# A change to a kernel

A Trainium2 kernel in raw Bass. Each change is traced through the code before it is run; then its result is given, and at the end why.

## The inputs

From the reference program:

~~~python
kernel_name = 'mk_seq_postln_d2_jaxref_r8_aa3fa8'
~~~

The reference program's inputs, by name, type and shape:

~~~text
L0_attn_x: float32 [4, 512, 128]
L0_attn_W_dkv: float32 [128, 32]
L0_attn_W_uk: float32 [32, 512]
L0_attn_W_uv: float32 [32, 512]
L0_attn_W_dq: float32 [128, 64]
L0_attn_W_uq: float32 [64, 512]
L0_attn_W_qr: float32 [64, 256]
L0_attn_W_kr: float32 [128, 32]
L0_attn_W_out: float32 [512, 128]
L0_attn_idx_wq: float32 [128, 256]
L0_attn_idx_wk: float32 [128, 64]
L0_attn_idx_w: float32 [4]
L0_attn_raw_delta: float32 [16]
L0_ffn_input_ids: int32 [2, 64]
L0_ffn_gate_w: float32 [16, 128]
L0_ffn_gate_b: float32 [16]
L0_ffn_w13: float32 [16, 128, 128]
L0_ffn_w2: float32 [16, 128, 64]
L0_ffn_w13_s: float32 [128, 128]
L0_ffn_w2_s: float32 [128, 64]
L1_attn_in_proj_w: float32 [512, 128]
L1_attn_conv_w: float32 [256, 1, 4]
L1_attn_conv_b: float32 [256]
L1_attn_x_proj_w: float32 [40, 256]
L1_attn_dt_proj_w: float32 [256, 8]
L1_attn_dt_proj_b: float32 [256]
L1_attn_A_log: float32 [256, 16]
L1_attn_D: float32 [256]
L1_attn_out_proj_w: float32 [128, 256]
L1_ffn_wg: float32 [128, 8]
L1_ffn_W: float32 [8, 128, 128]
L1_ffn_b: float32 [8, 128]
~~~

## The kernel

This version passes the check below. Parts that the changes do not touch are left out, as marked.

~~~python
from contextlib import ExitStack, contextmanager
import numpy as np
import concourse.bass as bass
from concourse import mybir
F32 = mybir.dt.float32
F16 = mybir.dt.float16
BF16 = mybir.dt.bfloat16
U32 = mybir.dt.uint32
ALU = mybir.AluOpType
ACT = mybir.ActivationFunctionType
AX = mybir.AxisListType
B, L, D = 4, 512, 128
P = 128
NT = L // P
NH, DH, DR, DC, DQ = 8, 64, 32, 32, 64
HALF = DR // 2
# ... lines 17 to 19 left out
NCOL = P // 4
# ... lines 21 to 25 left out
DI, DS, DCONV, DTR = 256, 16, 4, 8
# ... lines 27 to 32 left out
    def __init__(self, sem, per, unit=1, first=0):
        self.sem, self.per, self.unit, self.first, self.k = sem, per, unit, first, 0
    def up(self):
        self.k = self.k % self.per + 1
        return self.unit
    def now(self, b):
        return self.at(b, self.k)
    def at(self, b, k):
        row, ahead = b if isinstance(b, tuple) else (b, 0)
        return row * (self.per * self.unit) + (self.first + k + ahead * self.per) * self.unit
# ... lines 43 to 46 left out
def build(nc, x, w128, w64, consts, setup_c, out, at128, at64, atc, ats):
    with ExitStack() as ctx:
        def sb(name, shape, dt=F32):
            return ctx.enter_context(nc.sbuf_tensor(name, shape, dt))
        def semaphore(name):
            return ctx.enter_context(nc.semaphore(name))
        def signal(name, per, unit=1, first=0):
            s = Signal(semaphore(name), per, unit, first)
            signals[name] = s
            return s
        signals = {}
        bank = [ctx.enter_context(nc.psum_tensor(f"bank{n}", [P, 512], F32)) for n in range(8)]
# ... lines 59 to 88 left out
        trig = sb("trig", [P, 2, 9, HALF])
# ... lines 90 to 104 left out
        tparts = sb("tparts", [P, NT, 3, 64], BF16)
        prev_c = sb("prev_c", [64, 3, DC])
# ... lines 107 to 111 left out
        idxT = sb("idxT", [P, NCOL], U32)
        idxh = sb("idxh", [P, NCOL], F16)
        q_e = sb("q_e", [P, 3, 256])
        kr_e = q_e[:, :, 0:NT * DR].rearrange("p s (n c) -> p s n c", n=NT)
        SR = sb("SR", [P, 8, 32])
        SRd = sb("SRd", [P, 8, 32])
        PR = sb("PR", [P, 8, 32])
        PT = sb("PT", [P, 8, 32])
# ... lines 120 to 138 stand in the diff
        PL = relu_s[:, 0:2, :].rearrange("p a (b c) -> p (a b) c", b=2)
        PLT1 = sb("PLT1", [TOPK, 4, P])
        PLT2 = sb("PLT2", [P, 4, P])
        ml = sb("ml", [P, NH])
        nml = sb("nml", [P, NH])
        ll = sb("ll", [P, NH])
        mj = sb("mj", [P, NH])
        dm = sb("dm", [P, 2, NH])
        em = sb("em", [P, 2, NH])
        den = sb("den", [P, 4, NH])
        fac = sb("fac", [P, 2, NH])
        OLT = sb("OLT", [P, 2, P])
        On = sb("On", [P, 2, NH, DC])
# ... lines 152 to 166 left out
        SG = sb("SG", [P, 2, L])
# ... lines 168 to 173 left out
        U = sb("U", [P, 2, L])
        XD = sb("XD", [DTR + 2 * DS, L])
        DEL = sb("DEL", [P, 2, L])
        DU = sb("DU", [P, 2, L])
# ... lines 178 to 180 left out
        BC = sb("BC", [P, ROWS_AHEAD, 2, L])
        hs = SG
# ... lines 183 to 185 left out
        ps1 = sb("ps1", [P, 3, NT])
        mk = sb("mk", [P, NT, NE2])
        mk_bf = sb("mk_bf", [P, NT, NE2], BF16)
# ... lines 189 to 195 stand in the diff
        scr = nc.dram_tensor("rows_bounce", [2, P, NH * 34], F32, kind="Internal").ap()
        comb_rows = nc.dram_tensor("comb_rows", [NE, L], F32, kind="Internal").ap()
        bc_rows = nc.dram_tensor("bc_rows", [2 * DS, L], F32, kind="Internal").ap()
        s_load = semaphore("weights_loaded")
        s_later = semaphore("later_weights_loaded")
        set_v = Signal(semaphore("setup_vector"), SET_VEC)
# ... lines 202 to 210 left out
        vec = signal("vector_step", PER["vec"])
        vec2 = signal("vector_step_rest", PER["vec2"])
        vec_k = signal("vector_step_keys", PER["vec_k"])
        act_s = signal("scalar_step", PER["act"])
        act_k = signal("scalar_step_keys", PER["act_k"])
        act2 = signal("scalar_step_rest", PER["act2"])
# ... lines 217 to 233 left out
        qT_sb = signal("qt_in_sbuf", NT + 1)
        idx_ok = signal("idx_columns_ready", NT)
        ib_ps = signal("idx_spread_in_psum", 8 * NT)
# ... lines 237 to 246 stand in the diff
        qt_ok = signal("query_columns_ready", NT)
        qbd_ok = signal("query_columns_spread", NT)
        psum_ok = signal("picked_prob_sums_ready", NT)
        pbd_ps = signal("picked_probs_spread_in_psum", NT)
        pbd_ok = signal("picked_probs_spread", NT)
        ro_ps = signal("picked_out_in_psum", NT)
# ... lines 253 to 360 left out
        def _(sp):
# ... lines 362 to 438 left out
        def _(pe):
            mm = pe.matmul
# ... lines 441 to 449 left out
            def merge_out(b, i):
                pe.wait_ge(oT_sb.sem, oT_sb.at(b, i + 1))
                for k in range(2):
                    m = mm(bank[4][:, 0:P], OT[:, k, :], WVO[:, k, :], start=(k == 0), stop=(k == 1))
                m.then_inc(at_ps.sem, at_ps.up())
            def keys(b):
# ... lines 456 to 460 left out
                yield
                pe.wait_ge(xt_sb.sem, xt_sb.at(b, 1))
# ... lines 463 to 468 stand in the diff
                pe.wait_ge(proj_sb.sem, proj_sb.at(b, 1))
                mm(bank[1][0:64, :], w("dq"), XT[:, :], start=True, stop=True).then_inc(proj_ps.sem, proj_ps.up())
                for i in range(NT):
                    mm(bank[0][:, i * 64:(i + 1) * 64], XT[:, i * P:(i + 1) * P], w("kv"), start=True, stop=True)
                for i in range(1, NT):
                    m = mm(bank[0][0:64, 256 + 32 * i:288 + 32 * i], XT[:, i * P - 64:i * P], w("kv")[:, 0:DC],
# ... lines 475 to 484 left out
            def tiles(b):
                for i in range(NT):
                    Wi, W0 = index_width(i), first_width(i)
                    c0 = 96 - W0
                    if i == 0:
                        pe.wait_ge(kt_sb.sem, kt_sb.at(b, 1))
# ... lines 491 to 496 stand in the diff
                                      start=True, stop=True).then_inc(ix_ps.sem, ix_ps.up())
                    pe.wait_ge(ix_relu.sem, ix_relu.at(b, 4 * i + 1))
                    mm(bank[0][:, :], CQ[:, i * P:(i + 1) * P], WQ[:, :, :].rearrange("p a c -> p (a c)"),
# ... lines 500 to 515 left out
                    def local_scores(g):
                        sc = [bank[2 + hh % 2][:, 256 * (hh // 2):256 * (hh // 2) + 224] for hh in range(4)]
                        for hh in range(4):
                            mm(sc[hh][:, c0:224], ident_bf[:, :], lmask_bf[:, min(i, 1), c0:224], start=(hh < 2), stop=False,
                               skip_group_check=True)
                        for hh in range(4):
                            h = 4 * g + hh
                            o = 64 * (h % 2)
                            if i == 0:
                                mm(sc[hh][:, 0:96], QAT[o:o + 64, h // 2, :], KT[o:o + 64, 0:96], start=False, stop=True,
                                   skip_group_check=True)
# ... lines 527 to 573 left out
                    def spread(r):
# ... lines 575 to 579 left out
                        for q in range(4):
                            t = 4 * r + q
                            m = mm(bank[r % 2][:, q * P:(q + 1) * P], idxh[:, t:t + 1].to_broadcast([P, P]),
                                   ident_h[:, :], start=True, stop=True)
                        m.then_inc(ib_ps.sem, ib_ps.up())
                    def pick(r):
                        c = r // 2
                        pe.wait_ge(oh_ok.sem, oh_ok.at(b, 8 * i + r + 1))
# ... lines 588 to 602 stand in the diff
                    spread(1)
                    local_rows(1)
                    yield
                    if i == 0:
                        pe.wait_ge(parts_ok.sem, parts_ok.at(b, 1))
                    for c in range(4):
                        pick(2 * c)
                        if c < 3:
                            spread(2 * c + 2)
                        pick(2 * c + 1)
# ... lines 613 to 628 stand in the diff
                    pe.wait_ge(pr_ok.sem, pr_ok.at(b, i + 1))
                    pe.sem_inc(hold_pe, 1)
                    of_bb = ident.rearrange("p (a b h) -> p b a h", a=4, b=4)
                    for xx in range(8):
                        for bb in range(4):
                            m = mm(bank[0][32 * bb:32 * bb + 32, 256 + 32 * xx:288 + 32 * xx], PR[:, xx, :], of_bb[:, bb, :, :],
                                   start=True, stop=True, skip_group_check=True)
# ... lines 636 to 638 left out
                    for t in range(NCOL):
                        xx, a = t // 4, t % 4
                        m = mm(bank[1][32 * a:32 * a + 32, 32 * xx:32 * xx + 32],
                               PBD[:, xx, a, :, :].rearrange("p b h -> p (b h)"), G[:, t, 0:DC], start=True, stop=True)
                    m.then_inc(ro_ps.sem, ro_ps.up())
# ... lines 644 to 660 left out
            def rest(b, alone=False):
# ... lines 662 to 685 left out
                for p in range(9):
# ... lines 687 to 693 left out
                    mm(bank[k0][0:rows, :], wg, XRT[:, :], start=True, stop=True).then_inc(ga_ps.sem, ga_ps.up())
# ... lines 695 to 792 left out
            pe.wait_ge(set_v.sem, SET_VEC)
# ... lines 794 to 796 left out
        def _(act):
            A = act.activation
            def softplus_logs(b, step, src, steps, done):
                A(steps[0], src, ACT.Abs).then_inc(step.sem, step.up())
                act.wait_ge(step.sem, step.at(b, step.k))
                A(steps[1], steps[0], ACT.Exp, scale=-1.0).then_inc(step.sem, step.up())
                act.wait_ge(step.sem, step.at(b, step.k))
                A(steps[2], steps[1], ACT.Ln, bias=one[:, :]).then_inc(done.sem, done.up())
            def keys(b):
                act.wait_ge(xt_ps.sem, xt_ps.at(b, 1))
                A(XT[:, :], bank[0][:, :], ACT.Copy).then_inc(xt_sb.sem, xt_sb.up())
                yield
                for k, dst in enumerate((KI[:, :], QI[:, 0, :], QI[:, 1, :], CQ[:, :])):
                    act.wait_ge(proj_ps.sem, proj_ps.at(b, k + 1))
                    src = bank[1][0:64, :] if k == 3 else bank[1 + k][:, :]
                    A(dst, src, ACT.Copy).then_inc(proj_sb.sem, proj_sb.up())
# ... lines 813 to 817 left out
                A(KT[:, :], bank[1][:, :], ACT.Copy).then_inc(kt_sb.sem, kt_sb.up())
                yield
            def tiles(b):
                for i in range(NT):
# ... lines 822 to 827 left out
                        A(relu_s[:, h, 0:Wi], bank[h][:, 0:Wi], ACT.Relu).then_inc(ix_relu.sem, ix_relu.up())
                    act.wait_ge(q_ps.sem, q_ps.at(b, i + 1))
                    if i >= 1:
# ... lines 831 to 836 stand in the diff
                        A(em[:, :, :], dm[:, :, :], ACT.Exp, scale=SCALE).then_inc(em_ok.sem, em_ok.up())
                    act.wait_ge(qT_ps.sem, qT_ps.at(b, 1 if i == 0 else i + 2))
                    A(QBT[:, :, :].rearrange("p a c -> p (a c)"), bank[2][:, :], ACT.Copy).then_inc(qT_sb.sem, qT_sb.up())
                    if i == 0:
                        act.wait_ge(qT_ps.sem, qT_ps.at(b, 2))
                        A(QAT[:, :, :].rearrange("p a c -> p (a c)"), bank[3][:, :], ACT.Copy).then_inc(qT_sb.sem, qT_sb.up())
                    yield
                    def local_probs(g):
# ... lines 845 to 847 left out
                        for hh in range(4):
                            h = 4 * g + hh
                            sc = bank[2 + hh % 2][:, 256 * (hh // 2) + c0:256 * (hh // 2) + 224]
                            m = A(PL[:, hh, c0:224], sc, ACT.Exp, scale=SCALE, bias=nml[:, h:h + 1],
                                  accum_out=ll[:, h:h + 1])
                        m.then_inc(pl_ok.sem, pl_ok.up())
                    def local_out_t(g):
# ... lines 855 to 857 left out
                        A(OLT[:, g, :], bank[4][:, 256 + P * g:256 + P * (g + 1)], ACT.Copy).then_inc(lt_sb.sem, lt_sb.up())
                    def local_keys(g):
# ... lines 860 to 864 left out
                        A(PLT1[0:W0, :, :].rearrange("p a c -> p (a c)"), bank[0][0:W0, :], ACT.Copy)
                        A(PLT2[:, :, :].rearrange("p a c -> p (a c)"), bank[1][:, :], ACT.Copy).then_inc(pt_sb.sem, pt_sb.up())
                    local_probs(0)
                    yield
                    if i >= 1:
                        act.wait_ge(oT_ps.sem, oT_ps.at(b, i))
                        A(OT[:, :, :].rearrange("p a c -> p (a c)"), bank[4][:, 256:512], ACT.Copy).then_inc(oT_sb.sem, oT_sb.up())
# ... lines 872 to 877 left out
                    def spread_query():
                        act.wait_ge(qt_ok.sem, qt_ok.at(b, i + 1))
# ... lines 880 to 887 stand in the diff
                        if r >= 2:
                            act.wait_ge(oh_ok.sem, oh_ok.at(b, 8 * i + r - 1))
                        A(ib[:, r % 2, :], bank[r % 2][:, :], ACT.Copy).then_inc(ib_sb.sem, ib_sb.up())
# ... lines 891 to 895 left out
                    for c in range(4):
                        if c < 3:
                            spread(2 * c + 2)
# ... lines 899 to 906 stand in the diff
                    A(PR[:, :, :], SRd[:, :, :], ACT.Exp, scale=SCALE).then_inc(pr_ok.sem, pr_ok.up())
                    yield
                    act.wait_ge(pbd_ps.sem, pbd_ps.at(b, i + 1))
                    for bb in range(4):
                        m = A(PBD[32 * bb:32 * bb + 32, :, :, bb, :],
                              bank[0][32 * bb:32 * bb + 32, 256:512].rearrange("p (x a h) -> p x a h", x=8, a=4), ACT.Copy)
                    m.then_inc(pbd_ok.sem, pbd_ok.up())
                    act.wait_ge(ro_ps.sem, ro_ps.at(b, i + 1))
# ... lines 915 to 918 left out
                    A(RO[:, :, 0:DC], bank[1][:, 0:256].rearrange("p (x c) -> p x c", x=8), ACT.Copy).then_inc(ro_sb.sem, ro_sb.up())
                    yield
            def merges(b):
                act.wait_ge(dm_ok.sem, dm_ok.at(b, NT))
                A(em[:, :, :], dm[:, :, :], ACT.Exp, scale=SCALE).then_inc(em_ok.sem, em_ok.up())
                yield
                act.wait_ge(oT_ps.sem, oT_ps.at(b, NT))
                A(OT[:, :, :].rearrange("p a c -> p (a c)"), bank[4][:, 256:512], ACT.Copy).then_inc(oT_sb.sem, oT_sb.up())
                yield
            def norm_scale(b, k):
                act.wait_ge(var_ok.sem, var_ok.at(b, k))
                A(lnv[:, :], mv[:, :, 1], ACT.Ln, bias=eps[:, :]).then_inc(act2.sem, act2.up())
                act.wait_ge(act2.sem, act2.at(b, act2.k))
                A(rstd[:, :], lnv[:, :], ACT.Exp, scale=-0.5).then_inc(rstd_ok.sem, rstd_ok.up())
            def close(b):
                norm_scale(b, 1)
            def rest(b, alone=False):
                def sigmoid_logs(src, dst, done):
                    A(dst, src, ACT.Abs).then_inc(act2.sem, act2.up())
                    act.wait_ge(act2.sem, act2.now(b))
                    A(dst, dst, ACT.Exp, scale=-1.0).then_inc(act2.sem, act2.up())
                    act.wait_ge(act2.sem, act2.now(b))
                    A(dst, dst, ACT.Ln, bias=one[:, :][0:dst.shape[0], :]).then_inc(done.sem, done.up())
                act.wait_ge(rest_done.sem, rest_done.at(b, 0))
                act.wait_ge(rT_ps.sem, rT_ps.at(b, 1))
                A(XRT[:, :], bank[5][:, :], ACT.Copy).then_inc(rT_sb.sem, rT_sb.up())
                act.wait_ge(rl_ps.sem, rl_ps.at(b, 1))
                A(rt[:, 0, :, :], bank[7][:, 0:NT * NE].rearrange("p (n e) -> p n e", n=NT), ACT.Exp, scale=-1.0).then_inc(rl_e.sem, rl_e.up())
                yield
                act.wait_ge(ct_ps.sem, ct_ps.at(b, 1))
                A(CT[:, :], bank[7][0:NE, :], ACT.Copy).then_inc(ct_sb.sem, ct_sb.up())
# ... lines 950 to 965 left out
                A(XRT[:, :], bank[5][:, :], ACT.Copy).then_inc(rT_sb.sem, rT_sb.up())
                yield
                for k in range(2):
                    act.wait_ge(xz_ps.sem, xz_ps.at(b, k + 1))
                    A(XP[:, k, DCONV - 1:], bank[5 + k][:, :], ACT.Copy).then_inc(xz_sb.sem, xz_sb.up())
# ... lines 971 to 988 left out
                A(XD[:, :], bank[7][0:40, :], ACT.Copy).then_inc(xd_sb.sem, xd_sb.up())
                yield
                act.wait_ge(dtx_ok.sem, dtx_ok.at(b, 1))
                A(dt_a, dt_x, ACT.Abs).then_inc(act2.sem, act2.up())
                act.wait_ge(act2.sem, act2.now(b))
                A(dt_b, dt_a, ACT.Exp, scale=-1.0).then_inc(act2.sem, act2.up())
                act.wait_ge(act2.sem, act2.now(b))
                A(dt_c, dt_b, ACT.Ln, bias=two[:, :]).then_inc(act2.sem, act2.up())
                act.wait_ge(act2.sem, act2.now(b))
                A(dt_c, dt_c, ACT.Exp, scale=-1.0).then_inc(dt_sp.sem, dt_sp.up())
# ... lines 999 to 1001 left out
                for n in range(DS):
                    for j in range(2):
                        if n >= 2:
                            act.wait_ge(scan_ok.sem, scan_ok.at(b, n - 1))
                        A(dA[:, n % 2, j, :], DEL[:, j, :], ACT.Exp, scale=Aneg[:, j, n:n + 1]).then_inc(dA_ok.sem, dA_ok.up())
# ... lines 1007 to 1013 left out
                A(XRT[:, :], bank[5][:, :], ACT.Copy).then_inc(rT_sb.sem, rT_sb.up())
# ... lines 1015 to 1020 left out
                A(GTs[:, :], bank[5][0:NE2, :], ACT.Copy).then_inc(gT_sb.sem, gT_sb.up())
# ... lines 1022 to 1028 left out
            A(dl[:, 0, :], w("rawd"), ACT.Exp, scale=-1.0).then_inc(s_seta, 1)
            A(Aneg[:, :, :].rearrange("p a c -> p (a c)"), w("alog").rearrange("p a c -> p (a c)"),
              ACT.Exp).then_inc(s_seta, 1)
            act.wait_ge(set_v.sem, SET_SIN)
            A(dl[:, 4, :], dl[:, 3, :], ACT.Sin)
            A(dl[:, 5, :], dl[:, 3, :], ACT.Sin, scale=0.5).then_inc(s_seta, 1)
            act.wait_ge(set_v.sem, SET_VEC)
# ... lines 1036 to 1044 left out
        def _(pool):
            def keys(b):
                for _ in range(KEY_PHASES):
                    yield
            def tiles(b):
                pool.wait_ge(attn_done.sem, attn_done.at(b, 0))
                pool.wait_ge(x_in.sem, x_in.at(b, 1))
# ... lines 1052 to 1071 stand in the diff
            def close(b):
                pass
            def rest(b, alone=False):
                pool.wait_ge(rest_done.sem, rest_done.at(b, 0))
                for _ in range(ROUTE_PHASES + 1):
                    yield
                for p in range(8):
# ... lines 1079 to 1082 left out
                    pool.tensor_tensor(HT_turn[turn_of(alone, p)], SG_turn[turn_of(alone, p)][:, 1, :], CB[:, p, :], ALU.mult).then_inc(ht_ok.sem, ht_ok.up())
                    yield
                    yield
                for _ in range(EXPERT_PHASES - 17 + NORM_PHASES + SCAN_IN_PHASES + DS + SCAN_OUT_PHASES + NORM_PHASES + TOP1_PHASES):
                    yield
            pool.wait_ge(set_v.sem, SET_VEC)
# ... lines 1089 to 1091 left out
        def _(dve):
            TT, TS, STT, CP = dve.tensor_tensor, dve.tensor_scalar, dve.scalar_tensor_tensor, dve.tensor_copy
            def keys(b):
# ... lines 1095 to 1106 left out
                STT(out=table[:, :, DC:64], in0=kv[:, :, DC:64], scalar=0.0, in1=kr_e[:, 2, :, :],
                         op0=ALU.max, op1=ALU.add).then_inc(vec_k.sem, vec_k.up())
                dve.wait_ge(vec_k.sem, vec_k.now(b))
# ... lines 1110 to 1113 left out
                m.then_inc(vec_k.sem, vec_k.up())
                dve.wait_ge(vec_k.sem, vec_k.now(b))
# ... lines 1116 to 1119 left out
                CP(tparts[:, :, 0, :], table[:, :, :]).then_inc(vec_k.sem, vec_k.up())
                dve.wait_ge(vec_k.sem, vec_k.now(b))
                TT(tres[:, 0, :, :], table[:, :, :], tparts[:, :, 0, :], ALU.subtract).then_inc(vec_k.sem, vec_k.up())
                dve.wait_ge(vec_k.sem, vec_k.now(b))
                CP(tparts[:, :, 1, :], tres[:, 0, :, :]).then_inc(vec_k.sem, vec_k.up())
                dve.wait_ge(vec_k.sem, vec_k.now(b))
                TT(tres[:, 1, :, :], tres[:, 0, :, :], tparts[:, :, 1, :], ALU.subtract).then_inc(vec_k.sem, vec_k.up())
                dve.wait_ge(vec_k.sem, vec_k.now(b))
                CP(tparts[:, :, 2, :], tres[:, 1, :, :]).then_inc(parts_ok.sem, parts_ok.up())
                dve.wait_ge(parts_ok.sem, parts_ok.now(b))
                yield
            def merge_a(b, i):
                dve.wait_ge(rb_in.sem, rb_in.at(b, i + 1))
                TT(mj[:, :], ml[:, :], RB[:, :, 32], ALU.max).then_inc(vec.sem, vec.up())
                dve.wait_ge(vec.sem, vec.now(b))
                TT(dm[:, 0, :], ml[:, :], mj[:, :], ALU.subtract)
                TT(dm[:, 1, :], RB[:, :, 32], mj[:, :], ALU.subtract).then_inc(dm_ok.sem, dm_ok.up())
                dve.wait_ge(dm_ok.sem, dm_ok.now(b))
            def merge_b(b, i):
# ... lines 1139 to 1141 left out
                TT(den[:, 1, :], RB[:, :, 33], em[:, 1, :], ALU.mult).then_inc(vec.sem, vec.up())
                dve.wait_ge(vec.sem, vec.now(b))
                TT(den[:, 2, :], den[:, 0, :], den[:, 1, :], ALU.add).then_inc(vec.sem, vec.up())
                dve.wait_ge(vec.sem, vec.now(b))
                dve.reciprocal(den[:, 3, :], den[:, 2, :]).then_inc(vec.sem, vec.up())
                dve.wait_ge(vec.sem, vec.now(b))
                TT(fac[:, :, :], em[:, :, :], den[:, 3, :].unsqueeze(1).to_broadcast([P, 2, NH]), ALU.mult).then_inc(vec.sem, vec.up())
                dve.wait_ge(vec.sem, vec.now(b))
                TT(On[:, 0, :, :], bank[4][:, 0:256].rearrange("p (h c) -> p h c", h=NH),
                   fac[:, 0, :].unsqueeze(2).to_broadcast([P, NH, DC]), ALU.mult)
                TT(On[:, 1, :, :], RB[:, :, 0:DC], fac[:, 1, :].unsqueeze(2).to_broadcast([P, NH, DC]), ALU.mult).then_inc(vec.sem, vec.up())
                dve.wait_ge(vec.sem, vec.now(b))
                TT(On[:, 0, :, :], On[:, 0, :, :], On[:, 1, :, :], ALU.add).then_inc(on_ok.sem, on_ok.up())
                dve.wait_ge(on_ok.sem, on_ok.now(b))
            def merge_c(b, i):
                dve.wait_ge(at_ps.sem, at_ps.at(b, i + 1))
                dve.wait_ge(x_copied.sem, x_copied.at(b, 1))
                TT(Y1[:, i, :], bank[4][:, 0:P], Y1[:, i, :], ALU.add).then_inc(at_used.sem, at_used.up())
            def tiles(b):
                def rotate(dst, src, n, cos, sin, tc, tsn, done):
                    for s, tmp in ((cos, tc), (sin, tsn)):
                        m = TT(tmp.rearrange("p n (k c) -> p n k c", k=2), src.rearrange("p n (k c) -> p n k c", k=2),
                               s.unsqueeze(1).unsqueeze(1).to_broadcast([P, n, 2, HALF]), ALU.mult)
                    m.then_inc(vec.sem, vec.up())
                    dve.wait_ge(vec.sem, vec.now(b))
                    TT(dst[:, :, 0:HALF], tc[:, :, 0:HALF], tsn[:, :, HALF:DR], ALU.subtract)
                    TT(dst[:, :, HALF:DR], tc[:, :, HALF:DR], tsn[:, :, 0:HALF], ALU.add).then_inc(done.sem, done.up())
                    dve.wait_ge(done.sem, done.now(b))
                for i in range(NT):
# ... lines 1171 to 1175 left out
                    for h in range(1, NIH):
                        dve.wait_ge(ix_relu.sem, ix_relu.at(b, 4 * i + h + 1))
                        STT(out=score[:, 0, 0:Wi], in0=relu_s[:, h, 0:Wi], scalar=w("idxw")[:, h:h + 1],
                                 in1=score[:, 0, 0:Wi], op0=ALU.mult, op1=ALU.add).then_inc(ix_used.sem, ix_used.up())
# ... lines 1180 to 1182 left out
                    TT(score[:, 0, lo:Wi], score[:, 0, lo:Wi], mask, ALU.add).then_inc(vec.sem, vec.up())
                    dve.wait_ge(vec.sem, vec.now(b))
                    yield
                    dve.wait_ge(q_sp.sem, q_sp.at(b, i + 1))
                    STT(out=muq[:, :, :].rearrange("p h c -> p (h c)"), in0=bank[0][:, 0:256], scalar=0.0,
                             in1=q_e[:, 2, :], op0=ALU.max, op1=ALU.add).then_inc(vec.sem, vec.up())
# ... lines 1189 to 1195 stand in the diff
                        cur, nxt = score[:, r % 2, 0:Wi], score[:, (r + 1) % 2, 0:Wi]
                        dve.sem_inc(hold_dve, 1)
                        dve.max(top[:, 8 * r:8 * r + 8], cur).then_inc(vec.sem, vec.up())
                        dve.wait_ge(vec.sem, vec.now(b))
# ... lines 1200 to 1203 left out
                        m.then_inc(vec.sem, vec.up())
                        dve.wait_ge(vec.sem, vec.now(b))
                    def local_max(g):
# ... lines 1207 to 1211 left out
                        m.then_inc(vec.sem, vec.up())
                        dve.wait_ge(vec.sem, vec.now(b))
# ... lines 1214 to 1225 left out
                    dve.transpose(idxT[:, :], idx[:, :]).then_inc(vec.sem, vec.up())
                    dve.wait_ge(vec.sem, vec.now(b))
                    CP(idxh[:, :], idxT[:, :]).then_inc(idx_ok.sem, idx_ok.up())
                    dve.wait_ge(idx_ok.sem, idx_ok.now(b))
                    local_max(1)
                    if i >= 1:
                        merge_c(b, i - 1)
                    yield
# ... lines 1234 to 1240 stand in the diff
                        if 8 * i + r >= 2:
                            dve.wait_ge(g_round.sem, g_round.at(b, 8 * i + r - 1))
                        for kt in range(i + 1):
                            m = TS(onehot[:, r % 2, kt, :], ib[:, r % 2, :], co("pos")[:, kt:kt + 1], None, ALU.is_equal)
# ... lines 1245 to 1263 stand in the diff
                        if c >= 1:
                            turned(c - 1)
                        yield
                    turned(3)
                    yield
                    dve.wait_ge(sr_ps.sem, sr_ps.at(b, i + 1))
                    sp_ = bank[0][:, 0:256].rearrange("p (x j) -> p x j", x=8)
                    if i == 0:
                        TT(SR[:, :, :], sp_, co("rmask"), ALU.add).then_inc(vec.sem, vec.up())
                        dve.wait_ge(vec.sem, vec.now(b))
                        sp_ = SR[:, :, :]
                    else:
                        dve.wait_ge(ro_st.sem, ro_st.at(b, 16 * i))
                    dve.tensor_reduce(RO[:, :, 32], sp_, AX.X, ALU.max).then_inc(vec.sem, vec.up())
                    dve.wait_ge(vec.sem, vec.now(b))
                    TT(SRd[:, :, :], sp_, RO[:, :, 32:33].to_broadcast([P, 8, 32]), ALU.subtract).then_inc(sr_d.sem, sr_d.up())
# ... lines 1280 to 1282 left out
                    dve.tensor_reduce(RO[:, :, 33], PR[:, :, :], AX.X, ALU.add).then_inc(psum_ok.sem, psum_ok.up())
# ... lines 1284 to 1300 left out
            def norm_rows(b, Y, k, dst, done):
# ... lines 1302 to 1304 left out
                m.then_inc(done.sem, done.up())
                dve.wait_ge(done.sem, done.at(b, done.k))
            def close(b):
                dve.wait_ge(at_ps.sem, at_ps.at(b, NT))
                dve.wait_ge(x_copied.sem, x_copied.at(b, 1))
                TT(Y1[:, NT - 1, :], bank[4][:, 0:P], Y1[:, NT - 1, :], ALU.add).then_inc(at_used.sem, at_used.up())
# ... lines 1311 to 1314 left out
            def rest(b, alone=False):
# ... lines 1316 to 1318 left out
                TS(rt[:, 1, :, :], rt[:, 0, :, :], 1.0, None, ALU.add).then_inc(vec2.sem, vec2.up())
# ... lines 1320 to 1322 left out
                TT(rt[:, 3, :, :], rt[:, 2, :, :], w("gb").unsqueeze(1).to_broadcast([P, NT, NE]), ALU.add).then_inc(vec2.sem, vec2.up())
# ... lines 1324 to 1382 left out
                for j in range(2):
# ... lines 1384 to 1387 left out
                    for k in range(1, DCONV):
                        done = cv_ok if k == DCONV - 1 else vec2
# ... lines 1390 to 1516 left out
                TT(cum[:, :], cum[:, :], csum[:, :], ALU.add).then_inc(vec2.sem, vec2.up())
                dve.wait_ge(vec2.sem, vec2.now(b))
                CP(cum_bf[:, :], cum[:, :]).then_inc(vec2.sem, vec2.up())
# ... lines 1520 to 1522 left out
                TT(Y2[:, :, :], bank[7][:, :].rearrange("p (n d) -> p n d", n=NT), XR[:, :, :], ALU.add).then_inc(vec2.sem, vec2.up())
                dve.wait_ge(vec2.sem, vec2.now(b))
                for i in range(NT):
                    for k in range(2):
                        dve.wait_ge(e_ps.sem, e_ps.at(b, 2 * i + k + 1))
                        for e in range(4):
                            done = e_used if e == 3 else vec2
                            STT(out=Y2[:, i, :], in0=bank[5 + k][:, e * P:(e + 1) * P], scalar=gate[:, i, 4 * k + e:4 * k + e + 1],
                                in1=Y2[:, i, :], op0=ALU.mult, op1=ALU.add).then_inc(done.sem, done.up())
                            dve.wait_ge(done.sem, done.now(b))
# ... lines 1533 to 1553 left out
            TS(Aneg[:, :, :], Aneg[:, :, :], -1.0, None, ALU.mult).then_inc(set_v.sem, set_v.up())
            dve.wait_ge(set_v.sem, set_v.k)
            TS(dl[:, 1, :], dl[:, 0, :], 1.0, None, ALU.add).then_inc(set_v.sem, set_v.up())
            dve.wait_ge(set_v.sem, set_v.k)
            dve.reciprocal(dl[:, 2, :], dl[:, 1, :]).then_inc(set_v.sem, set_v.up())
            dve.wait_ge(set_v.sem, set_v.k)
            TS(dl[:, 3, :], dl[:, 2, :], -2.0 * np.pi, np.pi, ALU.mult, ALU.add).then_inc(set_v.sem, set_v.up())
            dve.wait_ge(set_v.sem, set_v.k)
            TS(dl[:, 3, :], dl[:, 3, :], 3.1415925, -3.1415925, ALU.min, ALU.max).then_inc(set_v.sem, set_v.up())
            dve.wait_ge(set_v.sem, set_v.k)
# ... lines 1564 to 1568 left out
            TT(dl[:, 6, :], dl[:, 5, :], dl[:, 5, :], ALU.mult).then_inc(set_v.sem, set_v.up())
            dve.wait_ge(set_v.sem, set_v.k)
            TS(dl[:, 6, :], dl[:, 6, :], 2.0, -1.0, ALU.mult, ALU.add)
            TS(dl[:, 7, :], dl[:, 4, :], -1.0, None, ALU.mult).then_inc(set_v.sem, set_v.up())
            dve.wait_ge(set_v.sem, set_v.k)
            cd = dl[:, 6, :].unsqueeze(1).to_broadcast([P, 9, HALF])
            sd = dl[:, 7, :].unsqueeze(1).to_broadcast([P, 9, HALF])
            trig_t = Y1[:, :, :].rearrange("p n d -> p (n d)")[:, 0:18 * HALF].rearrange("p (s a c) -> p s a c", s=2, a=9)
            TT(trig[:, 0, :, :], once("cosb"), cd, ALU.mult)
            TT(trig_t[:, 0, :, :], once("sinb"), sd, ALU.mult)
            TT(trig[:, 1, :, :], once("sinb"), cd, ALU.mult)
            TT(trig_t[:, 1, :, :], once("cosb"), sd, ALU.mult).then_inc(set_v.sem, set_v.up())
            dve.wait_ge(set_v.sem, set_v.k)
# ... lines 1582 to 1596 stand in the diff
    where, cols, off = {}, [], 0
    for name, a in pieces.items():
        a = np.asarray(a)
# ... lines 1600 to 1606 left out
def constants():
    p = np.arange(P)[:, None]
    c = np.arange(P)[None, :]
    theta = (1.0 / np.float32(10000.0) ** (2.0 * np.arange(HALF, dtype=np.float32) / DR)).astype(np.float32)
# ... lines 1611 to 1622 left out
    a, bb, xx, j = (np.arange(P) // 32)[:, None, None], (np.arange(P) // 8 % 4)[:, None, None], \
# ... lines 1624 to 1673 left out
~~~

## The check

Each version is built for the chip and then run in the instruction-level simulator with its race detector on. The run must end, and the outputs must be finite and agree with the reference within bounds. A version can fail by a data race, a semaphore race, a deadlock, NaN or inf, wrong values, a read of memory that it has not written, or a refusal by the build. The simulator fills memory that was never written with NaN and refuses most reads of bytes that still belong to an earlier tile.

## Change 1, to the kernel above

~~~diff
--- before.py
+++ after.py
@@ -120,19 +120,18 @@
         muq, qr_c, qr_s = SR, SRd, PT
         krot = PR[:, :, :].rearrange("p (s n) c -> p s n c", s=2)
         QA = sb("QA", [P, NH, 2, 32])
+        QS = sb("QS", [P, NH, 32])
         QB = sb("QB", [P, NH, 2, 32])
         KD = QB[:, :, :, :].rearrange("p (n a) k c -> p n a (k c)", n=NT)
         QBT = sb("QBT", [P, 4, P])
-        QT = sb("QT", [P, NH, 2, NCOL])
-        QBD = sb("QBD", [P, NCOL, 2, 4, NH])
+        QT = sb("QT", [P, 3, NCOL, NH])
+        QBD = sb("QBD", [P, 3, NCOL, 4, NH])
         ib = sb("ib", [P, 2, 4 * P], F16)
         onehot = sb("onehot", [P, 2, NT, 4 * P], BF16)
         QAT = onehot[:, 1, :, :].rearrange("p n c -> p (n c)").bitcast(F32)[:, 0:4 * P].rearrange("p (a c) -> p a c", a=4)
-        G = sb("G", [P, NCOL, 64])
-        g_c = sb("g_c", [P, 8, DR])
-        g_s = sb("g_s", [P, 2, 8, DR])
-        GR = sb("GR", [P, 8, DR])
-        GT = sb("GT", [P, 2, NCOL, 32])
+        G = sb("G", [P, NCOL, DC])
+        GT = sb("GT", [P, 3, NCOL, 32])
+        rank_turn = sb("rank_turn", [P, 2, 32])
         PBD = sb("PBD", [P, 8, 4, 4, NH])
         RO = sb("RO", [P, 8, 34])
         RB = sb("RB", [P, NH, 34])
@@ -189,7 +188,7 @@
         keep = sb("keep", [P, NT, NE2])
         gate = sb("gate", [P, NT, NE2])
         csum = sb("csum", [P, NE2])
-        SG_turn = (SG, G[:, 0:2 * L // 64, :].rearrange("p (k n) c -> p k (n c)", k=2))
+        SG_turn = (SG, G[:, :, :].rearrange("p (k n) c -> p k (n c)", k=2))
         HT_turn = (HT[:, :], KI[:, :])
         GTs = CT[0:NE2, :]
         OUT = CV[:, :, :].rearrange("p j t -> p (j t)")[:, 0:NT * D].rearrange("p (n d) -> p n d", n=NT)
@@ -237,10 +236,10 @@
         ib_sb = signal("idx_spread_in_sbuf", 8 * NT)
         oh_ok = signal("onehot_round_ready", 8 * NT)
         g_round = signal("rows_round_in_psum", 8 * NT)
-        g_sb = signal("rows_in_sbuf", 4 * NT)
-        g_sin = signal("rows_sin_ready", 4 * NT)
-        g_rot = signal("rows_turned", 4 * NT)
-        gt_ok = signal("picked_keys_ready", NT)
+        g_sb = signal("picked_latents_ready", 4 * NT)
+        qa_ok = signal("query_turned_by_place", NT)
+        qs_ok = signal("query_swapped", NT)
+        gt_ok = signal("picked_keys_ready", 4 * NT)
         sr_ps = signal("picked_scores_in_psum", NT)
         sr_d = signal("picked_scores_shifted", NT)
         pr_ok = signal("picked_probs_ready", NT)
@@ -463,6 +462,7 @@
                 if isinstance(b, tuple):
                     pe.wait_ge(ro_sb.sem, ro_sb.at(b[0], NT))
                     pe.wait_ge(g_sb.sem, g_sb.at(b[0], 4 * NT))
+                    pe.wait_ge(gt_ok.sem, gt_ok.at(b[0], 4 * NT))
                 mm(bank[1][:, :], w("wk2"), XT[:, :], start=True, stop=True).then_inc(proj_ps.sem, proj_ps.up())
                 mm(bank[2][:, :], w("wq")[:, 0:P], XT[:, :], start=True, stop=True).then_inc(proj_ps.sem, proj_ps.up())
                 mm(bank[3][:, :], w("wq")[:, P:2 * P], XT[:, :], start=True, stop=True).then_inc(proj_ps.sem, proj_ps.up())
@@ -491,6 +491,7 @@
                     else:
                         pe.wait_ge(ro_sb.sem, ro_sb.at(b, i))
                         pe.wait_ge(g_sb.sem, g_sb.at(b, 4 * i))
+                        pe.wait_ge(gt_ok.sem, gt_ok.at(b, 4 * i))
                     for h in range(NIH):
                         o = 64 * (h % 2)
                         mm(bank[h][:, 0:Wi], QI[o:o + 64, h // 2, i * P:(i + 1) * P], KI[o:o + 64, 0:Wi],
@@ -588,15 +589,19 @@
                         if r % 2 == 0:
                             if c >= 2:
                                 pe.wait_ge(g_sb.sem, g_sb.at(b, 4 * i + c - 1))
+                                pe.wait_ge(gt_ok.sem, gt_ok.at(b, 4 * i + c - 1))
                             else:
                                 pe.wait_ge(pl_ok.sem, pl_ok.at(b, 2 * i + 2))
-                        for q in range(4):
+                        chosen = onehot[:, r % 2, :, :].rearrange("p n (q bb j) -> p n bb q j", q=4, bb=4)
+                        for kind in range(2):
+                            at = 256 * kind + P * (r % 2)
                             for kt in range(i + 1):
                                 for part in range(3):
-                                    m = mm(bank[2 + c % 2][:, (4 * (r % 2) + q) * 64:(4 * (r % 2) + q + 1) * 64],
-                                           onehot[:, r % 2, kt, q * P:(q + 1) * P],
-                                           tparts[:, kt, part, :], start=(kt == 0 and part == 0),
-                                           stop=(kt == i and part == 2))
+                                    for bb in range(4):
+                                        m = mm(bank[2 + c % 2][32 * bb:32 * bb + 32, at:at + P],
+                                               tparts[:, kt, part, 32 * kind:32 * kind + 32], chosen[:, kt, bb, :, :],
+                                               start=(r % 2 == 0 and kind == 0 and kt == 0 and part == 0),
+                                               stop=(kt == i and part == 2), skip_group_check=True)
                         m.then_inc(g_round.sem, g_round.up())
                     spread(0)
                     local_out(1)
@@ -613,16 +618,17 @@
                         if c < 3:
                             spread(2 * c + 3)
                         yield
-                    pe.wait_ge(gt_ok.sem, gt_ok.at(b, i + 1))
+                    pe.wait_ge(gt_ok.sem, gt_ok.at(b, 4 * i + 4))
+                    pe.wait_ge(g_sb.sem, g_sb.at(b, 4 * i + 4))
                     pe.wait_ge(qbd_ok.sem, qbd_ok.at(b, i + 1))
                     pe.wait_ge(ib_sb.sem, ib_sb.at(b, 8 * i + 8))
                     pe.sem_inc(hold_pe, 1)
                     for t in range(NCOL):
                         xx, a = t // 4, t % 4
-                        for kind in range(2):
+                        for kind in range(3):
                             m = mm(bank[0][32 * a:32 * a + 32, 32 * xx:32 * xx + 32],
-                                   QBD[:, t, kind, :, :].rearrange("p b h -> p (b h)"), GT[:, kind, t, :],
-                                   start=(kind == 0), stop=(kind == 1))
+                                   QBD[:, kind, t, :, :].rearrange("p b h -> p (b h)"), GT[:, kind, t, :],
+                                   start=(kind == 0), stop=(kind == 2))
                     m.then_inc(sr_ps.sem, sr_ps.up())
                     yield
                     yield
@@ -831,6 +837,9 @@
                         act.wait_ge(q_rows.sem, q_rows.at(b, i))
                     softplus_logs(b, act_s, bank[0][:, 0:256], [q_e[:, s, :] for s in range(3)], q_sp)
                     yield
+                    act.wait_ge(qa_ok.sem, qa_ok.at(b, i + 1))
+                    A(QS[:, :, 0:HALF], QA[:, :, 1, HALF:DR], ACT.Copy)
+                    A(QS[:, :, HALF:DR], QA[:, :, 1, 0:HALF], ACT.Copy, scale=-1.0).then_inc(qs_ok.sem, qs_ok.up())
                     yield
                     if i >= 1:
                         act.wait_ge(dm_ok.sem, dm_ok.at(b, i))
@@ -880,8 +889,7 @@
                         if i >= 1:
                             act.wait_ge(sr_ps.sem, sr_ps.at(b, i))
                         for bb in range(4):
-                            m = A(QBD[32 * bb:32 * bb + 32, :, :, bb, :].rearrange("p t k h -> p k t h"),
-                                  QT[32 * bb:32 * bb + 32, :, :, :].rearrange("p h k t -> p k t h"), ACT.Copy)
+                            m = A(QBD[32 * bb:32 * bb + 32, :, :, bb, :], QT[32 * bb:32 * bb + 32, :, :, :], ACT.Copy)
                         m.then_inc(qbd_ok.sem, qbd_ok.up())
                     def spread(r):
                         act.wait_ge(ib_ps.sem, ib_ps.at(b, 8 * i + r + 1))
@@ -899,8 +907,8 @@
                             spread(2 * c + 3)
                         act.wait_ge(g_round.sem, g_round.at(b, 8 * i + 2 * c + 2))
                         if i >= 1 and c == 0:
-                            act.wait_ge(ro_ps.sem, ro_ps.at(b, i))
-                        A(G[:, 8 * c:8 * c + 8, :].rearrange("p a c -> p (a c)"), bank[2 + c % 2][:, :], ACT.Copy).then_inc(g_sb.sem, g_sb.up())
+                            act.wait_ge(sr_ps.sem, sr_ps.at(b, i))
+                        A(GT[:, 0, 8 * c:8 * c + 8, :].rearrange("p t j -> p (t j)"), bank[2 + c % 2][:, 0:256], ACT.Copy).then_inc(g_sb.sem, g_sb.up())
                         yield
                     yield
                     act.wait_ge(sr_d.sem, sr_d.at(b, i + 1))
@@ -1052,20 +1060,8 @@
                 pool.wait_ge(xt_ps.sem, xt_ps.at(b, 1))
                 pool.sem_inc(hold_pool, 1)
                 pool.tensor_copy(Y1[:, :, :], X[:, :, :]).then_inc(x_copied.sem, x_copied.up())
-                for i in range(NT):
-                    for _ in range(7):
-                        yield
-                    for c in range(4):
-                        pool.wait_ge(g_sb.sem, g_sb.at(b, 4 * i + c + 1))
-                        if 4 * i + c >= 2:
-                            pool.wait_ge(g_rot.sem, g_rot.at(b, 4 * i + c - 1))
-                        sn = trig[:, 1, 8, :].unsqueeze(1).to_broadcast([P, 8, HALF])
-                        part = G[:, 8 * c:8 * c + 8, :]
-                        pool.tensor_tensor(g_s[:, c % 2, :, 0:HALF], part[:, :, DC:DC + HALF], sn, ALU.mult)
-                        pool.tensor_tensor(g_s[:, c % 2, :, HALF:DR], part[:, :, DC + HALF:64], sn, ALU.mult).then_inc(g_sin.sem, g_sin.up())
-                        yield
-                    for _ in range(TILE_PHASES - 11):
-                        yield
+                for _ in range(NT * TILE_PHASES):
+                    yield
             def merges(b):
                 for _ in range(MERGE_PHASES):
                     yield
@@ -1189,7 +1185,7 @@
                     dve.wait_ge(vec.sem, vec.now(b))
                     CP(QA[:, :, 0, :], bank[0][:, 256:512].rearrange("p (h c) -> p h c", h=NH))
                     CP(QB[:, :, 0, :], bank[0][:, 256:512].rearrange("p (h c) -> p h c", h=NH))
-                    rotate(QA[:, :, 1, :], muq[:, :, :], NH, trig[:, 0, i, :], trig[:, 1, i, :], qr_c[:, :, :], qr_s[:, :, :], vec)
+                    rotate(QA[:, :, 1, :], muq[:, :, :], NH, trig[:, 0, i, :], trig[:, 1, i, :], qr_c[:, :, :], qr_s[:, :, :], qa_ok)
                     rotate(QB[:, :, 1, :], muq[:, :, :], NH, trig[:, 0, 4 + i, :], trig[:, 1, 4 + i, :], qr_c[:, :, :], qr_s[:, :, :], q_rows)
                     yield
                     def top8(r):
@@ -1234,7 +1230,9 @@
                     yield
                     if i >= 1:
                         dve.wait_ge(qbd_ok.sem, qbd_ok.at(b, i))
-                    dve.transpose(QT[:, :, :, :], QA[:, :, :, :]).then_inc(qt_ok.sem, qt_ok.up())
+                    dve.wait_ge(qs_ok.sem, qs_ok.at(b, i + 1))
+                    dve.transpose(QT[:, 0:2, :, :].rearrange("p k t h -> p h k t"), QA[:, :, :, :])
+                    dve.transpose(QT[:, 2, :, :].rearrange("p t h -> p h t"), QS[:, :, :]).then_inc(qt_ok.sem, qt_ok.up())
                     yield
                     def onehots(r):
                         dve.wait_ge(ib_sb.sem, ib_sb.at(b, 8 * i + r + 1))
@@ -1245,19 +1243,12 @@
                         m.then_inc(oh_ok.sem, oh_ok.up())
                     def turned(c):
                         dve.wait_ge(g_sb.sem, g_sb.at(b, 4 * i + c + 1))
-                        part = G[:, 8 * c:8 * c + 8, :]
-                        TT(g_c[:, :, :].rearrange("p x (k c) -> p x k c", k=2),
-                                part[:, :, DC:64].rearrange("p x (k c) -> p x k c", k=2),
-                                trig[:, 0, 8, :].unsqueeze(1).unsqueeze(1).to_broadcast([P, 8, 2, HALF]), ALU.mult).then_inc(vec.sem, vec.up())
-                        dve.wait_ge(vec.sem, vec.now(b))
-                        dve.wait_ge(g_sin.sem, g_sin.at(b, 4 * i + c + 1))
-                        TT(GR[:, :, 0:HALF], g_c[:, :, 0:HALF], g_s[:, c % 2, :, HALF:DR], ALU.subtract)
-                        TT(GR[:, :, HALF:DR], g_c[:, :, HALF:DR], g_s[:, c % 2, :, 0:HALF], ALU.add).then_inc(g_rot.sem, g_rot.up())
-                        dve.wait_ge(g_rot.sem, g_rot.now(b))
-                        dve.transpose(GT[:, 0, 8 * c:8 * c + 8, :], part[:, :, 0:DC])
-                        done = gt_ok if c == 3 else vec
-                        dve.transpose(GT[:, 1, 8 * c:8 * c + 8, :], GR[:, :, :]).then_inc(done.sem, done.up())
-                        dve.wait_ge(done.sem, done.now(b))
+                        if c == 0 and i >= 1:
+                            dve.wait_ge(ro_ps.sem, ro_ps.at(b, i))
+                        picked = bank[2 + c % 2][:, :].rearrange("p (k t j) -> p k t j", k=2, t=8)
+                        TT(GT[:, 1:3, 8 * c:8 * c + 8, :], picked[:, 1:2, :, :].to_broadcast([P, 2, 8, 32]),
+                           rank_turn[:, :, :].unsqueeze(2).to_broadcast([P, 2, 8, 32]), ALU.mult)
+                        dve.transpose(G[:, 8 * c:8 * c + 8, :], picked[:, 0, :, :]).then_inc(gt_ok.sem, gt_ok.up())
                     for c in range(4):
                         onehots(2 * c)
                         onehots(2 * c + 1)
@@ -1582,15 +1573,22 @@
             TT(trig[:, 0, :, :], trig[:, 0, :, :], trig_t[:, 0, :, :], ALU.subtract)
             TT(trig[:, 1, :, :], trig[:, 1, :, :], trig_t[:, 1, :, :], ALU.add).then_inc(set_v.sem, set_v.up())
             dve.wait_ge(set_v.sem, set_v.k)
+            rank_trig = SR[:, 0:2, :].rearrange("p s (k c) -> p s k c", k=2)
+            for k in range(2):
+                m = CP(rank_trig[:, :, k, :], trig[:, :, 8, :])
+            m.then_inc(set_v.sem, set_v.up())
+            dve.wait_ge(set_v.sem, set_v.k)
+            dve.transpose(rank_turn[:, :, :], SR[:, 0:2, :]).then_inc(set_v.sem, set_v.up())
+            dve.wait_ge(set_v.sem, set_v.k)
             assert set_v.k == SET_VEC
             dve.sem_inc(attn_done.sem, 1)
             dve.sem_inc(rest_done.sem, 1)
             rows_loop(keys, tiles, merges, close, rest, dve.Fori)
         for name, s in signals.items():
             assert s.k == s.per, f"{name} rises {s.k} times in a batch row, not {s.per}"
-PER = {"vec": 121, "vec2": 70, "vec_k": 6, "act": 8, "act2": 33, "act_k": 2}
+PER = {"vec": 89, "vec2": 70, "vec_k": 6, "act": 8, "act2": 33, "act_k": 2}
 SET_SIN = 5
-SET_VEC = 9
+SET_VEC = 11
 KEY_PHASES, TILE_PHASES, MERGE_PHASES = 3, 14, 2
 ROUTE_PHASES, EXPERT_PHASES, NORM_PHASES, SCAN_IN_PHASES, SCAN_OUT_PHASES, TOP1_PHASES = 2, 19, 1, 9, 1, 10
 def pack(pieces, rows):
~~~

### Trace

1. The hunks, in order.
- Buffers: new QS and rank_turn; QT, QBD and GT get three kinds; G is 32 wide; g_c, g_s and GR are gone.
- SG_turn takes all of G.
- Signals: g_sin and g_rot go; qa_ok and qs_ok (NT each) arrive; gt_ok becomes 4*NT.
- PE: three places gain gt_ok waits on banks 2/3; `pick` writes latents by 32-partition quadrant; scores use three kinds.
- ACT: writes QS; copies QT to QBD without permuting; copies bank columns 0:256 to GT[:, 0].
- Pool: per-round sine work removed.
- DVE: rotate signals qa_ok; two transposes make QT; `turned` builds GT[:, 1:3] and G from PSUM.
- Setup: rank_turn; PER vec 121 to 89; SET_VEC 9 to 11.

2. Layout of a pick. Column t=4r+q of idxT holds, at partition 32bb+j, query 32bb+t and rank j. `chosen[:, kt, bb, :, :]` is [128,4,32]: q step 128, j step 1. The stationary `tparts[...32*kind:32*kind+32]` has M=32. The output is partitions 32bb.., columns at..at+128, with at = 256*kind + 128*(r%2). For r=2c+1, q=2 the column is 128+64+j = 32*6+j, which is local t=6. `picked` with k=2, t=8, j=32 reads exactly that. A 2-D output with a 3-D moving operand already stands in the of_bb matmuls. Both operands are bf16.

3. Can the accumulation lose partial sums? The start flag is set only for r even, kind 0, kt 0, part 0, once for each bb. The Trainium skill's PSUM page says that `first_mm` clears bits over the bank times the quadrants written, so the start for bb=1 leaves quadrant 0 alone. Tile 0: the start writes columns 0:128 and parts 1 and 2 add. Kind 1 at 256:384 finds clear bits: part 0 overwrites, parts 1 and 2 add. Round r odd has no start; columns 128:256 and 384:512 are still clear and behave likewise. Tile 3 adds 12 terms per column. Nothing printed between picks 2c and 2c+1 touches that bank (spreads use 0/1). Sums come out whole.

4. Arithmetic of the turn. The old key gave k1·cos−k2·sin and k2·cos+k1·sin. The product with q is cos(q1k1+q2k2)+sin(q2k1−q1k2). QS is q2 in the low half and −q1 in the high half (`scale=-1.0`; ACTIVATE applies scale first). GT[:,1]=k·cos and GT[:,2]=k·sin, matching QT kinds 1 and 2. rank_turn[32bb+c, s, j] is the block transpose of trig[32bb+j, s, 8, c%16], the same per-partition factor that G's row j received. Signs and indices agree.

5. Transposes. QA[32bb+t,h,k,c] goes to QT[32bb+c,k,t,h] through a view h, k, t: three free dimensions, 32 elements innermost. QS fills kind 2. `QBD[32*bb.., :, :, bb, :]` and QT are both [32,3,32,8]. `G` receives picked[:,0] transposed: G[32bb+j,t,c], as the output matmuls need. VectorE may read fp32 PSUM. The TT has one PSUM input, and in1 has free dimensions 2, 8, 32, so three at most. QBD's zero fill is in left-out lines; its rank remains five.

6. Is there a bank conflict between ACT and DVE on bank 2+c%2? ACT reads columns 0:256, then increments g_sb. `turned` opens with `dve.wait_ge(g_sb.sem, ... 4 * i + c + 1)`, so DVE starts after that read. PE refills the bank two rounds later: c=2 waits g_sb and gt_ok at 4i+1, c=3 at 4i+2. The next tile's index matmuls wait gt_ok 4i, and the next row's keys wait 4*NT. All three refill routes carry both readers.

7. Same-engine completions. The TT into GT[:,1:3] has no increment; the transpose behind it raises gt_ok. The skill calls the VectorE and ScalarE queues strict FIFO, and neither instruction reads the other's output. The same holds for the QT pair and the QS pair, whose last member carries the increment.

8. Reuse of GT, G and QS.
- GT[:,0]: at i≥1, c=0, ACT waits sr_ps at i.
- GT[:,1:3]: DVE waited sr_ps in the previous tile before shifting scores.
- G: the old reader is the output matmul; `dve.wait_ge(ro_ps.sem, ro_ps.at(b, i))` covers i≥1. At a new row, close waited at_ps at NT, issued by PE behind the output matmuls, and matmuls complete in order.
- QS: ACT waited qt_ok of tile i in spread_query before rewriting it.
- QA: DVE waited qs_ok before the transposes, so the next CP cannot overtake ACT's read.
- QT: the qbd_ok wait remains.

PE reads GT and G after gt_ok 4i+4, g_sb 4i+4 and qbd_ok.

9. Deadlock? ACT's qa_ok wait sits in a formerly empty phase. DVE raises qa_ok after q_sp, which ACT issued the phase before. Pick(4) needs gt_ok 4i+1, from turned(0) after onehots(3); onehots(3) needs g_round of pick(1), already issued. Pick(6) needs turned(1), after onehots(5), which needs pick(3). turned(0) needs g_sb of round 0, and ACT's copy needs pick(1). Each arrow points backward.

10. Counts. vec loses one per tile in rotate (4) and four plus three per tile in `turned` (28): 121−32=89. gt_ok 16, g_sb 16, qa_ok 4, qs_ok 4. set_v gains two, so 11; SET_SIN at 5 precedes them. rank_trig is copied after the trig wait, and the transpose follows another wait. SR is written whole in [:,0:2,:] before the transpose.

11. Pool lost its g_sb, g_rot waits. Does KI as HT_turn lean on them? Pool's product there consumes SG_turn, derived from gate matmuls that PE issues after the attention matmuls in the alone part; the waits are in left-out lines. Pool yields remain 14 per tile (7+4+3). SG_turn's view is k=2, n=16, c=32: 512 each.

12. Space per partition: QS +1024, QT +1024, QBD +4096, G −4096, g_c/g_s/GR −4096, GT +4096, rank_turn +256: +2304 bytes. The total cannot be formed from printed lines.

13. Weighing: no printed line yields a race, cycle or wrong index. The riskiest access is DVE's PSUM read of banks 2/3 beside ACT and PE, closed by the g_sb wait in `turned` and the added gt_ok waits on PE. The quadrant-wise start is next, closed by the zero-region rule. Residual doubt is SBUF space and hidden lines. The forecast is a pass.

Verdict before the run: it passes the check (chance of passing: 82 in 100).

### Result

The version passed the check. It also gave the right result on a Trainium2 chip.

## Why change 1 passed

A near version failed with a data race:

~~~text
PsumBankConflict: PSUM bank conflict (core 0): DVE READ(bank2) and the earlier Activation READ(bank2) both use PSUM bank 2, partitions 0-31, and nothing orders them: the earlier instruction is Activation instruction #47 and engine DVE is only synchronized with Activation instructions through #46.
Prior Instruction I-12358 : ACT Activation wait:S[rows_round_in_psum]>=2 out=[dt.float32@GT_set:[[3072, 128], [1, 256]]] in=[dt.float32@bank2_set:[[512, 128], [1, 256]], 0, 1, 0] func=ActivationFunctionType.Copy  update:S[picked_latents_ready]++1
[cut]
~~~

From that version to this one:

~~~diff
--- before.py
+++ after.py
@@ -1243,5 +1243,5 @@
                         m.then_inc(oh_ok.sem, oh_ok.up())
                     def turned(c):
-                        dve.wait_ge(g_round.sem, g_round.at(b, 8 * i + 2 * c + 2))
+                        dve.wait_ge(g_sb.sem, g_sb.at(b, 4 * i + c + 1))
                         if c == 0 and i >= 1:
                             dve.wait_ge(ro_ps.sem, ro_ps.at(b, i))
~~~

The easiest place to break is PSUM bank `2 + c % 2`, which now has two readers. Activation copies `bank[2 + c % 2][:, 0:256]` into `GT[:, 0, ...]`, and `turned(c)` on DVE transposes those same columns and multiplies columns 256:512.

Both need the matmuls counted by `g_round`, but that count does not order them against each other. `dve.wait_ge(g_sb.sem, g_sb.at(b, 4 * i + c + 1))` does: the Activation copy raises `g_sb` on completion.

The near version waited on `g_round` at `8 * i + 2 * c + 2`, the value Activation also waits for. The message names the pair: a DVE read of bank2 and Activation instruction I-12358, a read of bank2 that waits for `rows_round_in_psum` >= 2 and updates `picked_latents_ready`. DVE was synchronized only through Activation instruction #46, and this read is #47.

The deciding rule is on the skill's PSUM page and in the message: two engines may not be in one bank and 32-partition quadrant together, two reads included. Disjoint columns would not help. That page reports wrong data and error 1004 on trn2 for such reads; the near version on a chip is not run.

Refill is closed on PE by the paired `g_sb` and `gt_ok` waits.

The trace in hindsight. The forecast was right. Step 6 decided it: it named the two readers of bank `2+c%2`, quoted the `g_sb` wait in `turned`, and covered the refills by PE. The recounts hold: `vec` 121−32=89, `gt_ok` 16, `SET_VEC` 11, space +2304 bytes, and 12 terms per column in the last tile. Step 11 rested on left-out lines for Pool's use of `SG_turn` and `KI`, and step 5 left QBD's zero fill to unseen lines. Step 12 could not form the space total. The pass settles that the build found room and that the checker found no race in the hidden parts; the chip run gave the right result with the quadrant-wise start flags.

To carry over. When a change gives a PSUM bank a second reading engine, check that one reader waits on the other's completion, not only on the matmul that both need, and that the refill waits for both.
